# A change to a kernel

A Trainium2 kernel in raw Bass for eight cores. Each change is traced through the code before it is run; then its result is given, and at the end why.

## The inputs

From the reference program:

~~~python
kernel_name = 'mk_conv_preact_d4_conv_nchw1024_r4_341577'
~~~

The reference program's inputs, by name, type and shape, before any split over the cores:

~~~text
x: float32 [16, 256, 32, 32]
L0_conv_W: float32 [8, 32, 288]
L0_conv_b: float32 [8, 32]
L1_conv_weight: float32 [256, 256]
L1_conv_bias: float32 [256, 1]
L2_conv_w_qkv: float32 [768, 256]
L2_conv_w_lin: float32 [256, 256, 1, 1]
L2_conv_b_lin: float32 [256]
L3_conv_w_qkv: float32 [768, 256]
L3_conv_w_lin: float32 [256, 256, 1, 1]
L3_conv_b_lin: float32 [256]
~~~

## The kernel

This version passes the check below.

~~~python
from collections import namedtuple
from contextlib import ExitStack
import concourse.bass as bass
import numpy as np
from concourse import mybir
F32 = mybir.dt.float32
ALU = mybir.AluOpType
ACT = mybir.ActivationFunctionType
AX = mybir.AxisListType
CORES = 8
P = 128
ALL_B, C, HH, WW = 16, 256, 32, 32
B = ALL_B // CORES
N = HH * WW
CH = C // P
GN_EPS = 1e-5
CG = 32
GH = P // CG
K = 3
TAPS = K * K
PADW = WW + K - 1
ROWS = 16
PART = ROWS + K - 1
PIECES = CH * 2
HEADS, D = 16, 16
I = D // 2
TOK4 = N // C
SCALE = D ** -0.5
BANK = 512
U = C // P
Q, KEY = 0, 1
SQ = 32
TB = P // SQ
S = SQ // TB
TL = 2
TH = SQ // TL
A, Bs = 0, 1
EVENTS = [("conv0", 0), ("conv1", 0), ("conv0", 1), ("conv1", 1), (A, 0), (A, 1)]
EV = {e: i for i, e in enumerate(EVENTS)}
Tile = namedtuple("Tile", "layer batch j t")
TILES = [Tile(layer, b, j, (layer * B + b) * TOK4 + j) for layer in (A, Bs) for b in range(B) for j in range(TOK4)]
LAST = len(TILES) - 1
LAYER = B * TOK4
E_HALVES = ((D // 2, D), (0, D // 2))
ZEROS = 6
def tile(t):
    return TILES[t] if 0 <= t <= LAST else None
def quadrant(g, q):
    return g ^ (q // 2 | q % 2 << 1)
def ends(t):
    return t and t.layer == A and t.j == TOK4 - 1
def late_input(t):
    return t and t.layer == Bs and t.j == 0
def build(nc, xr, x, w0, w1, b1, wq, wl, bl, rope, y):
    ctx = ExitStack()
    with ctx:
        def sb(name, shape):
            return ctx.enter_context(nc.sbuf_tensor(name, shape, F32))
        def sem(name):
            return ctx.enter_context(nc.semaphore(name))
        X = sb("X", [P, B, CH, N])
        rope_sb = sb("rope_sb", [P, 2, TOK4, U, 2, D])
        b1_sb = sb("b1_sb", [P, CH])
        bl_sb = sb("bl_sb", [P, 2, CH])
        w0_sb = sb("w0_sb", [P, PIECES, TAPS + 1, CG])
        ones = sb("ones", [P, BANK])
        w1_sb = sb("w1_sb", [P, CH, C])
        wq_sb = sb("wq_sb", [P, 2, CH, 3 * C])
        wl_sb = sb("wl_sb", [P, 2, CH, C])
        ne = len(EVENTS)
        bn6 = sb("bn6", [P, ne, CH, TOK4, 6])
        stats = sb("stats", [P, ne, 2, SQ])
        folded = sb("folded", [P, ne, 3, SQ])
        group_mv = sb("group_mv", [P, ne, 2, TB])
        group_ve = sb("group_ve", [P, ne, TB])
        group_neg = sb("group_neg", [P, ne, TB])
        mhalf = sb("mhalf", [P, TB])
        group_norm = sb("group_norm", [P, ne, 2, TB])
        norm = sb("norm", [P, ne, 2, SQ])
        XR = [sb(f"XR{b}", [P, PIECES, PART, PADW]) for b in range(B)]
        x_bn6 = sb("x_bn6", [P, B, PIECES, 6])
        x_stats = sb("x_stats", [P, B, 2, 2, SQ])
        x_folded = sb("x_folded", [P, B, 2, 3, SQ])
        x_group_mv = sb("x_group_mv", [P, B, 2, TB])
        x_group_ve = sb("x_group_ve", [P, B, TB])
        x_group_neg = sb("x_group_neg", [P, B, TB])
        x_group_norm = sb("x_group_norm", [P, B, 2, TB])
        x_norm = sb("x_norm", [P, B, 2, 2, SQ])
        TS = sb("TS", [P, CH, N])
        XN = [sb(f"XN{b}", [P, CH, N]) for b in range(B)]
        RA, RB = ([[sb(f"{n}{w}{i}", [P, U, C]) for i in range(2)] for w in (Q, KEY)] for n in ("RA", "RB"))
        E = [sb(f"E{i}", [P, U, C]) for i in range(2)]
        peak = sb("peak", [P, 2, 2, U, HEADS])
        total, rtotal = (sb(n, [P, 2, U, HEADS]) for n in ("total", "rtotal"))
        o_rtotal = sb("o_rtotal", [P, 2, U * HEADS])
        KZ = [sb(f"KZ{i}", [P, D, U + 1, HEADS]) for i in range(2)]
        QZ = [sb(f"QZ{i}", [P, HEADS, U + 1, D]) for i in range(2)]
        KT = [sb(f"KT{i}", [P, TH, U * D, TL]) for i in range(2)]
        QT = [sb(f"QT{i}", [P, TH, U * HEADS, TL]) for i in range(2)]
        VT = [sb(f"VT{i}", [P, TH, D, TL]) for i in range(2)]
        o_sums = [sb(f"o_sums{i}", [P, D + 1, U * HEADS]) for i in range(2)]
        o_sb = [sb(f"o_sb{i}", [P, D, U, HEADS]) for i in range(2)]
        lin_sb = [sb(f"lin_sb{i}", [P, CH, C]) for i in range(2)]
        last_x = sb("last_x", [P, CH, C])
        V4 = sb("V4", [P, TB, TH, D, TL])
        C4 = sb("C4", [P, TB, TH, D + 1, TL])
        pairs = [ctx.enter_context(nc.psum_tensor(f"pair{i}", [P, U * BANK], F32)) for i in range(4)]
        banks = [pair[:, c * BANK:(c + 1) * BANK] for pair in pairs for c in range(2)]
        CV = [pairs[b * CH:(b + 1) * CH] for b in range(B)]
        L1 = [[(0, banks[0]), (BANK, banks[1]), (N, banks[2]), (N + BANK, banks[3][:, 0:C]), (N + BANK + C, banks[5][:, 0:C])],
              [(n * BANK, banks[4 + n]) for n in range(4)]]
        L1_ALL = [len(L1[0]), len(L1[0]) + len(L1[1])]
        QB, CT, SPARE, W = banks[2:6]
        OT = pairs[3]
        W_HALVES = (W, banks[0])
        q_bank = [SPARE if late_input(t) else QB for t in TILES]
        KV = pairs[0][:].rearrange("p (u w n) -> p u w n", u=U, w=2)
        xr_loaded = [[sem(f"xr_loaded{b}{q}") for q in range(PIECES)] for b in range(B)]
        x_loaded = [[sem(f"x_loaded{b}{m}") for m in range(CH)] for b in range(B)]
        w0_loaded, w1_loaded = sem("w0_loaded"), sem("w1_loaded")
        attn_loaded = [sem(f"attn_loaded{layer}") for layer in (A, Bs)]
        ones_done, half_done, counts_done, zeros_done = sem("ones_done"), sem("half_done"), sem("counts_done"), sem("zeros_done")
        x_bn_done, x_aggr_done, x_fold_done, x_mv_done = sem("x_bn_done"), sem("x_aggr_done"), sem("x_fold_done"), sem("x_mv_done")
        x_ve_done, x_neg_done, x_rstd_done, x_shift_done = sem("x_ve_done"), sem("x_neg_done"), sem("x_rstd_done"), sem("x_shift_done")
        x_norm_ready, x_normed_act, x_normed_dve = sem("x_norm_ready"), sem("x_normed_act"), sem("x_normed_dve")
        taps_done = sem("taps_done")
        ts_done = [sem(f"ts_done{m}") for m in range(CH)]
        res_done, res_pool = sem("res_done"), sem("res_pool")
        bn_done = [sem(f"bn_done{e}") for e in range(ne)]
        aggr_done, fold_done, mv_done = sem("aggr_done"), sem("fold_done"), sem("mv_done")
        ve_done, neg_done, rstd_done, shift_done, norm_ready = sem("ve_done"), sem("neg_done"), sem("rstd_done"), sem("shift_done"), sem("norm_ready")
        xn1_done, l1_done, l1_sum = sem("xn1_done"), sem("l1_done"), sem("l1_sum")
        xn_done, kv_done, q_done = sem("xn_done"), sem("kv_done"), sem("q_done")
        rot_done = (sem("rotq_done"), sem("rotk_done"))
        vt_done, v4_done = sem("vt_done"), sem("v4_done")
        add_done = (sem("addq_done"), sem("addk_done"))
        peak_done = (sem("peakq_done"), sem("peakk_done"))
        sub_done = (sem("subq_done"), sem("subk_done"))
        exp_done = (sem("expq_done"), sem("expk_done"))
        sum_done, rsum_done, div_done = sem("sum_done"), sem("rsum_done"), sem("div_done")
        o_turned, o_rsum = sem("o_turned"), sem("o_rsum")
        kt_done, qt_done = sem("kt_done"), sem("qt_done")
        ctx_half, ctx_sum, ctx_done, o_sum, o_done = sem("ctx_half"), sem("ctx_sum"), sem("ctx_done"), sem("o_sum"), sem("o_done")
        lin_done, w_done, out_done, last_out = sem("lin_done"), sem("w_done"), sem("out_done"), sem("last_out")
        last_x_done = sem("last_x_done")
        stored = [sem(f"stored{i}") for i in range(2)]
        block = ctx.enter_context(nc.Block())
        def quads(a):
            return a.rearrange("p (e g j) -> p e g j", g=TB, j=TOK4)
        def natural(a):
            return a.rearrange("p (e j g) -> p e g j", g=TB, j=TOK4)
        @block.sync
        def _(sp):
            def load_x(b, m):
                sp.dma_start(X[:, b, m, :], x[b, m * P:(m + 1) * P, :]).then_inc(x_loaded[b][m], 16)
            def after_tap(b, tap):
                sp.wait_ge(taps_done, b * (TAPS + 1) + tap + 1)
            def load_pieces(b):
                for q in range(PIECES):
                    sp.dma_start(XR[b][:, q].rearrange("p r c -> p (r c)"), xr[b, :, q, :]).then_inc(xr_loaded[b][q], 16)
            load_pieces(0)
            sp.dma_start(w0_sb[:], w0).then_inc(w0_loaded, 16)
            load_pieces(1)
            sp.wait_ge(x_norm_ready, 1)
            load_x(0, 0)
            after_tap(0, 1)
            load_x(0, 1)
            after_tap(0, 4)
            sp.dma_start(w1_sb[:], w1).then_inc(w1_loaded, 16)
            sp.dma_start(b1_sb[:], b1).then_inc(w1_loaded, 16)
            after_tap(0, 6)
            load_x(1, 0)
            after_tap(0, 9)
            load_x(1, 1)
            for m in range(CH):
                after_tap(1, 2 + 2 * m)
                sp.dma_start(wq_sb[:, A, m], wq[:, A, m]).then_inc(attn_loaded[A], 16)
            after_tap(1, 6)
            sp.dma_start(rope_sb[:], rope).then_inc(attn_loaded[A], 16)
            after_tap(1, 8)
            sp.dma_start(wl_sb[:, A], wl[:, A]).then_inc(attn_loaded[A], 16)
            sp.dma_start(bl_sb[:], bl).then_inc(attn_loaded[A], 16)
            sp.wait_ge(kv_done, 1)
            sp.dma_start(wq_sb[:, Bs], wq[:, Bs]).then_inc(attn_loaded[Bs], 16)
            sp.dma_start(wl_sb[:, Bs], wl[:, Bs]).then_inc(attn_loaded[Bs], 16)
            for t in TILES[:LAST]:
                if t.layer == Bs:
                    sp.wait_ge(out_done, t.t + 1)
                    sp.dma_start(y[t.batch, :, t.j * C:(t.j + 1) * C].rearrange("(m p) n -> p m n", p=P),
                                 lin_sb[t.t % 2][:]).then_inc(stored[t.t % 2], 16)
            t = TILES[LAST]
            for n, (a, b) in enumerate(E_HALVES):
                sp.wait_ge(last_out, n + 1)
                sp.dma_start(y[t.batch, :, t.j * C + a * HEADS:t.j * C + b * HEADS].rearrange("(m p) n -> p m n", p=P),
                             lin_sb[LAST % 2][:, :, a * HEADS:b * HEADS]).then_inc(stored[LAST % 2], 16)
            for i in range(2):
                sp.wait_ge(stored[i], 16 * (B * TOK4 // 2 + (len(E_HALVES) - 1) * (i == LAST % 2)))
        @block.tensor
        def _(pe):
            def grouped(b):
                pe.wait_ge(x_normed_act, (b + 1) * 2)
                pe.wait_ge(x_normed_dve, (b + 1) * 2)
                pe.wait_ge(w0_loaded, 16)
                for tap in range(TAPS + 1):
                    kh, kw = divmod(tap, K)
                    for q in range(PIECES):
                        m, c = divmod(q, 2)
                        for g in range(GH):
                            r = quadrant(g, q)
                            rows = slice(r * CG, (r + 1) * CG)
                            image = XR[b][rows, q, kh:kh + ROWS, kw:kw + WW] if tap < TAPS else ones[rows, :]
                            last = pe.matmul(CV[b][m][g * CG:(g + 1) * CG, c * BANK:(c + 1) * BANK], w0_sb[rows, q, tap, :],
                                             image, start=tap == 0, stop=tap == TAPS, tile_position=(r * CG, g * CG))
                    last.then_inc(taps_done, 1)
            def pointwise(b):
                for m in range(CH):
                    pe.wait_ge(ts_done[m], b + 1)
                for at, out in L1[b]:
                    mo, n = divmod(at, N)
                    if at == N + BANK + C:
                        pe.wait_ge(ts_done[0], B)
                        pe.wait_ge(ts_done[1], B)
                    for k in range(CH):
                        pe.wait_ge(xn1_done, b * CH + k + 1)
                        last = pe.matmul(out, w1_sb[:, k, mo * P:(mo + 1) * P],
                                         XN[b][:, k, n:n + out.shape[1]], start=k == 0, stop=k == CH - 1)
                    last.then_inc(l1_done, 1)
            def keep_clock(n, bank=SPARE):
                for _ in range(n):
                    pe.matmul(bank, ones[:, 0:P], ones[:], start=True, stop=True)
            pe.wait_ge(ones_done, 1)
            pe.wait_ge(xr_loaded[0][2], 16)
            keep_clock(6)
            for b in range(B):
                grouped(b)
            pe.wait_ge(w1_loaded, 32)
            pointwise(0)
            keep_clock(6)
            def q(t):
                if late_input(t):
                    pe.wait_ge(rot_done[KEY], t.t - 1)
                    keep_clock(2)
                pe.wait_ge(xn_done, t.t + 1)
                if t.t and not late_input(t):
                    pe.wait_ge(rot_done[Q], t.t)
                for u in range(U):
                    for k in range(CH):
                        tokens = XN[t.batch][:, k, t.j * C + u * P:t.j * C + (u + 1) * P].rearrange("p (r g) -> p g r", g=TB)
                        for g in range(TB):
                            last = pe.matmul(q_bank[t.t][g * SQ:(g + 1) * SQ, u * C:(u + 1) * C], tokens[:, g],
                                             wq_sb[:, t.layer, k, 0:C], start=k == 0, stop=k == CH - 1,
                                             tile_position=(0, g * SQ))
                last.then_inc(q_done, 1)
            def kv(t):
                pe.wait_ge(xn_done, t.t + 1)
                if t.t:
                    pe.wait_ge(rot_done[KEY], t.t)
                    pe.wait_ge(vt_done, t.t)
                for u in range(U):
                    for k in range(CH):
                        last = pe.matmul(pairs[0][:, u * BANK:(u + 1) * BANK],
                                         XN[t.batch][:, k, t.j * C + u * P:t.j * C + (u + 1) * P],
                                         wq_sb[:, t.layer, k, C:3 * C], start=k == 0, stop=k == CH - 1)
                last.then_inc(kv_done, 1)
            def context(t):
                if t.t:
                    pe.wait_ge(ctx_done, t.t)
                pe.wait_ge(v4_done, t.t + 1)
                pe.wait_ge(kt_done, t.t + 1)
                for s in range(S):
                    for cg in range(TB):
                        tok = s * TB + cg
                        out = CT[cg * SQ:(cg + 1) * SQ, s * TB * D:(s + 1) * TB * D].rearrange("p (b e) -> p b e", b=TB)
                        last = pe.matmul(out, KT[t.t % 2][:, tok // TL, :, tok % TL], V4[:, :, tok // TL, :, tok % TL],
                                         start=True, stop=True, tile_position=(0, cg * SQ))
                last.then_inc(ctx_sum, 1)
            def attend(t):
                if t.t:
                    pe.wait_ge(o_turned, t.t)
                else:
                    pe.wait_ge(l1_sum, L1_ALL[1])
                pe.wait_ge(qt_done, t.t + 1)
                pe.wait_ge(ctx_done, t.t + 1)
                if t.t == LAST:
                    pe.wait_ge(ctx_half, 1)
                for s in range(S):
                    for tb in range(TB):
                        tok = tb * S + s
                        at = s // (S // 2) * BANK + s % (S // 2) * TB * (D + 1)
                        out = OT[tb * SQ:(tb + 1) * SQ, at:at + TB * (D + 1)].rearrange("p (b e) -> p b e", b=TB)
                        last = pe.matmul(out, QT[t.t % 2][:, tok // TL, :, tok % TL], C4[:, :, tok // TL, :, tok % TL],
                                         start=True, stop=True, tile_position=(0, tb * SQ))
                last.then_inc(o_sum, 1)
            def linear(t):
                if t.t:
                    pe.wait_ge(w_done, t.t)
                pe.wait_ge(o_done, t.t + 1)
                for m in range(CH):
                    for u in range(U):
                        last = pe.matmul(W[:, m * C:(m + 1) * C], wl_sb[:, t.layer, u, m * P:(m + 1) * P],
                                         o_sb[t.t % 2][:, :, u, :], start=u == 0, stop=u == U - 1)
                last.then_inc(lin_done, 1)
            pe.wait_ge(attn_loaded[A], 16 * 5)
            first, second, third = TILES[0:3]
            kv(first)
            q(first)
            pointwise(1)
            kv(second)
            context(first)
            q(second)
            kv(third)
            attend(first)
            q(third)
            pe.wait_ge(attn_loaded[Bs], 16 * 2)
            for t in TILES[1:]:
                n2, p = tile(t.t + 2), tile(t.t - 1)
                context(t)
                linear(p)
                if t.t == LAST - 1:
                    keep_clock(2)
                if n2:
                    q(n2)
                attend(t)
                if t.t == LAST - 1:
                    keep_clock(3)
                elif t.t == LAST:
                    keep_clock(2)
                if n2:
                    kv(n2)
            def last_linear():
                t = TILES[LAST]
                pe.wait_ge(w_done, LAST)
                for n, (a, b) in enumerate(E_HALVES):
                    pe.wait_ge(o_done, LAST + 1 + n)
                    for m in range(CH):
                        for u in range(U):
                            last = pe.matmul(W_HALVES[n][:, m * P:(m + 1) * P], wl_sb[:, t.layer, u, m * P:(m + 1) * P],
                                             o_sb[LAST % 2][:, a:b, u, :], start=u == 0, stop=u == U - 1)
                    last.then_inc(lin_done, 1)
            last_linear()
        @block.scalar
        def _(act):
            def normalize_pieces(b):
                act.wait_ge(x_norm_ready, b + 1)
                for q in range(2):
                    m, c = divmod(q, 2)
                    inside = XR[b][:, q, 1 - c:1 - c + ROWS + 1, 1:1 + WW]
                    act.activation(inside, inside, ACT.Identity, bias=x_norm[:, b, c, 1, m:m + 1],
                                   scale=x_norm[:, b, c, 0, m:m + 1]).then_inc(x_normed_act, 1)
            def normalize(e, b, dst, src, m):
                return act.activation(dst, src, ACT.Identity, bias=norm[:, e, 1, m:m + 1], scale=norm[:, e, 0, m:m + 1])
            def pointwise_input(b):
                act.wait_ge(norm_ready, EV["conv0", b] + 1)
                for m in range(CH):
                    normalize(EV["conv0", b], b, XN[b][:, m, :], X[:, b, m, :], m).then_inc(xn1_done, 1)
            act.wait_ge(zeros_done, ZEROS)
            act.wait_ge(ones_done, 1)
            for g in range(TB):
                rows = slice(g * SQ, (g + 1) * SQ)
                act.activation(C4[rows, g, :, D, :], ones[rows, 0:SQ].rearrange("p (a b) -> p a b", b=TL), ACT.Copy)
            for b in range(B):
                normalize_pieces(b)
            pointwise_input(0)
            def attention_input(t):
                if t.layer == A:
                    act.wait_ge(l1_done, L1_ALL[t.batch])
                    e = EV["conv1", t.batch]
                else:
                    act.wait_ge(kv_done, t.t - LAYER + 1)
                    act.wait_ge(q_done, t.t - LAYER + 1)
                    e = EV[A, t.batch]
                act.wait_ge(norm_ready, e + 1)
                for m in range(CH):
                    last = normalize(e, t.batch, XN[t.batch][:, m, t.j * C:(t.j + 1) * C].rearrange("p (c g) -> p c g", g=TB),
                                     X[:, t.batch, m, :].rearrange("p (c j g) -> p j c g", j=TOK4, g=TB)[:, t.j], m)
                last.then_inc(xn_done, 1)
            def exp(t, w):
                act.wait_ge(sub_done[w], t.t + 1)
                if w == Q:
                    if t.t >= 2:
                        act.wait_ge(qt_done, t.t - 1)
                    out = QZ[t.t % 2][:, :, 0:U + 1:2, :].rearrange("p m u n -> p u m n")
                    act.activation(out, RA[w][t.t % 2][:].rearrange("p u (m n) -> p u m n", n=D), ACT.Exp).then_inc(exp_done[w], 1)
                else:
                    act.activation(E[t.t % 2][:], RA[w][t.t % 2][:], ACT.Exp).then_inc(exp_done[w], 1)
            def spread_v(t, squares):
                if squares[0] == 0:
                    if t.t:
                        act.wait_ge(ctx_sum, t.t)
                    act.wait_ge(vt_done, t.t + 1)
                for tb in squares:
                    rows = slice(tb * SQ, (tb + 1) * SQ)
                    last = act.activation(V4[rows, tb], VT[t.t % 2][rows], ACT.Copy)
                if squares[-1] == TB - 1:
                    last.then_inc(v4_done, 1)
            def spread_context(t):
                if t.t:
                    act.wait_ge(o_sum, t.t)
                act.wait_ge(ctx_sum, t.t + 1)
                for cg in range(TB if t.t < LAST else TB // 2):
                    rows = slice(cg * SQ, (cg + 1) * SQ)
                    last = act.activation(C4[rows, cg, :, 0:D].rearrange("p a e b -> p a b e"),
                                          CT[rows, :].rearrange("p (s b e) -> p b s e", s=S, b=TB),
                                          ACT.Copy, scale=SCALE)
                last.then_inc(ctx_done, 1)
            def leave_linear(t):
                if t.t >= 2:
                    act.wait_ge(out_done, t.t - 1)
                if t.t >= B * TOK4 + 2:
                    act.wait_ge(stored[t.t % 2], 16 * ((t.t - B * TOK4) // 2))
                act.wait_ge(lin_done, t.t + 1)
                for m in range(CH):
                    last = act.activation(lin_sb[t.t % 2][:, m, :], W[:, m * C:(m + 1) * C], ACT.Identity,
                                          bias=bl_sb[:, t.layer, m:m + 1])
                last.then_inc(w_done, 1)
            def soften(t):
                spread_v(t, (0, 1))
                exp(t, KEY)
                spread_v(t, (2, 3))
                exp(t, Q)
            for t in TILES[0:2]:
                attention_input(t)
            pointwise_input(1)
            for t in TILES[2:TOK4]:
                attention_input(t)
            act.wait_ge(zeros_done, ZEROS)
            act.wait_ge(attn_loaded[A], 16 * 5)
            soften(TILES[0])
            for t in TILES:
                n1, n2, n3, p = tile(t.t + 1), tile(t.t + 2), tile(t.t + 3), tile(t.t - 1)
                spread_context(t)
                if late_input(n2):
                    attention_input(n2)
                if n1:
                    soften(n1)
                if p:
                    leave_linear(p)
                if n3 and t.t and not late_input(n3):
                    attention_input(n3)
        @block.vector
        def _(dve):
            def gn_fold(e):
                counts = (TOK4, TOK4) if EVENTS[e][0] == A else (2, 3) if EVENTS[e] == ("conv1", 0) else (2, 2)
                dve.wait_ge(bn_done[e], sum(counts))
                for m in range(CH):
                    last = dve.bn_aggr(stats[:, e, :, m], bn6[:, e, m, 0:counts[m], :])
                last.then_inc(aggr_done, 1)
                dve.wait_ge(aggr_done, e + 1)
                dve.transpose(folded[:, e, 1:3], stats[:, e]).then_inc(fold_done, 1)
                dve.wait_ge(fold_done, e + 1)
                for g in range(TB):
                    last = dve.bn_aggr(group_mv[:, e, :, g], folded[:, e, :, g * 8:(g + 1) * 8].rearrange("p s c -> p c s"))
                last.then_inc(mv_done, 1)
                dve.wait_ge(mv_done, e + 1)
                dve.tensor_scalar(group_ve[:, e], group_mv[:, e, 1], GN_EPS, None, ALU.add).then_inc(ve_done, 1)
                dve.tensor_scalar(group_neg[:, e], group_mv[:, e, 0], -1.0, None, ALU.mult).then_inc(neg_done, 1)
            def gn_end(e):
                dve.wait_ge(shift_done, e + 1)
                dve.transpose(norm[:, e], group_norm[:, e].unsqueeze(3).to_broadcast([P, 2, TB, 8])).then_inc(norm_ready, 1)
            def gn(e):
                gn_fold(e)
                gn_end(e)
            def half_stats(e, b, m, c):
                dve.bn_stats(bn6[:, e, m, c, :], X[:, b, m, c * BANK:(c + 1) * BANK]).then_inc(bn_done[e], 1)
            low, high = slice(0, P // 2), slice(P // 2, P)
            swapped = ((low, high), (high, low))
            def x_fold(b):
                for q in range(PIECES):
                    m, c = divmod(q, 2)
                    dve.wait_ge(xr_loaded[b][q], 16)
                    dve.bn_stats(x_bn6[:, b, q, :], XR[b][:, q, 1:1 + ROWS, 1:1 + WW]).then_inc(x_bn_done, 1)
                    dve.wait_ge(x_bn_done, PIECES * b + q + 1)
                    dve.bn_aggr(x_stats[:, b, c, :, m], x_bn6[:, b, q:q + 1, :]).then_inc(x_aggr_done, 1)
                dve.wait_ge(x_aggr_done, PIECES * (b + 1))
                dve.transpose(x_folded[:, b, 0, 1:3], x_stats[:, b, 0])
                for here, there in swapped:
                    last = dve.transpose(x_folded[here, b, 1, 1:3], x_stats[there, b, 1])
                last.then_inc(x_fold_done, 1)
                dve.wait_ge(x_fold_done, b + 1)
                for g in range(TB):
                    last = dve.bn_aggr(x_group_mv[:, b, :, g],
                                       x_folded[:, b, :, :, g * 8:(g + 1) * 8].rearrange("p k s c -> p k c s"))
                last.then_inc(x_mv_done, 1)
                dve.wait_ge(x_mv_done, b + 1)
                dve.tensor_scalar(x_group_ve[:, b], x_group_mv[:, b, 1], GN_EPS, None, ALU.add).then_inc(x_ve_done, 1)
                dve.tensor_scalar(x_group_neg[:, b], x_group_mv[:, b, 0], -1.0, None, ALU.mult).then_inc(x_neg_done, 1)
            def x_gn_end(b):
                dve.wait_ge(x_shift_done, b + 1)
                dve.transpose(x_norm[:, b, 0], x_group_norm[:, b].unsqueeze(3).to_broadcast([P, 2, TB, 8]))
                for here, there in swapped:
                    last = dve.transpose(x_norm[there, b, 1], x_group_norm[here, b].unsqueeze(3).to_broadcast([P // 2, 2, TB, 8]))
                last.then_inc(x_norm_ready, 1)
            def normalize_pieces(b):
                dve.wait_ge(x_norm_ready, b + 1)
                for q in range(2, PIECES):
                    m, c = divmod(q, 2)
                    inside = XR[b][:, q, 1 - c:1 - c + ROWS + 1, 1:1 + WW]
                    dve.tensor_scalar(inside, inside, x_norm[:, b, c, 0, m:m + 1], x_norm[:, b, c, 1, m:m + 1],
                                      ALU.mult, ALU.add).then_inc(x_normed_dve, 1)
            def trade(b, m):
                if b:
                    dve.wait_ge(res_done, m + 1)
                dve.wait_ge(taps_done, (b + 1) * (TAPS + 1))
                dve.transpose(TS[:, m, :].rearrange("p (w o) -> p w o", w=WW),
                              CV[b][m][:].rearrange("p (h w) -> p w h", h=HH)).then_inc(ts_done[m], 1)
            def add_traded(b, m):
                dve.wait_ge(ts_done[m], b + 1)
                dve.wait_ge(x_loaded[b][m], 16)
                dve.tensor_tensor(X[:, b, m, :], X[:, b, m, :], TS[:, m, :], ALU.add).then_inc(res_done, 1)
            def conv0_stats(b, m):
                if b and m == 0:
                    dve.wait_ge(res_pool, 1)
                else:
                    dve.wait_ge(res_done, b + m + 1)
                for c in range(2):
                    half_stats(EV["conv0", b], b, m, c)
            def pointwise_sum(b, q):
                at, out = L1[b][q]
                m, n = divmod(at, N)
                now = X[:, b, m, n:n + out.shape[1]]
                dve.wait_ge(l1_done, b * L1_ALL[0] + q + 1)
                dve.scalar_tensor_tensor(out=now, in0=out, scalar=b1_sb[:, m:m + 1], in1=now,
                                         op0=ALU.add, op1=ALU.add).then_inc(l1_sum, 1)
            def pointwise_stats(b, q):
                at, out = L1[b][q]
                m, n = divmod(at, N)
                dve.wait_ge(l1_sum, b * L1_ALL[0] + q + 1)
                dve.bn_stats(bn6[:, EV["conv1", b], m, q - 2 * m, :], X[:, b, m, n:n + out.shape[1]]).then_inc(bn_done[EV["conv1", b]], 1)
            dve.wait_ge(counts_done, 3)
            for b in range(B):
                x_fold(b)
                x_gn_end(b)
                normalize_pieces(b)
            for m in range(CH):
                trade(0, m)
            for m in range(CH):
                add_traded(0, m)
            for m in range(CH):
                conv0_stats(0, m)
            gn(EV["conv0", 0])
            for m in range(CH):
                trade(1, m)
            def rotate(t, w):
                src = q_bank[t.t].rearrange("p (u n) -> p u n", u=U) if w == Q else KV[:, :, 0, :]
                ra, rb = RA[w][t.t % 2][:], RB[w][t.t % 2][:]
                cos, sin = (rope_sb[:, w, t.j, :, k, :] for k in range(2))
                if w == Q:
                    src, ra, rb = (a.rearrange("p u (h d) -> p u h d", d=D) for a in (src, ra, rb))
                    cos, sin = (a.unsqueeze(2).to_broadcast([P, U, HEADS, D]) for a in (cos, sin))
                    halves = [(slice(None), slice(None), slice(None), slice(x * I, (x + 1) * I)) for x in range(2)]
                else:
                    src, ra, rb = (a.rearrange("p u (d h) -> p u d h", d=D) for a in (src, ra, rb))
                    cos, sin = (a.unsqueeze(3).to_broadcast([P, U, D, HEADS]) for a in (cos, sin))
                    halves = [(slice(None), slice(None), slice(x * I, (x + 1) * I), slice(None)) for x in range(2)]
                x0, x1 = halves
                dve.wait_ge(q_done if w == Q else kv_done, t.t + 1)
                dve.tensor_tensor(ra, src, cos, ALU.mult)
                dve.tensor_tensor(rb[x0], src[x1], sin[x0], ALU.mult)
                dve.tensor_tensor(rb[x1], src[x0], sin[x1], ALU.mult).then_inc(rot_done[w], 1)
            def softmax_axis(a, w):
                return a[:].rearrange("p u (m n) -> p u m n", n=D)
            def peaks(t, w):
                dve.wait_ge(add_done[w], t.t + 1)
                dve.tensor_reduce(peak[:, t.t % 2, w], softmax_axis(RA[w][t.t % 2], w), AX.X, ALU.max).then_inc(peak_done[w], 1)
            def sums(t):
                dve.wait_ge(exp_done[KEY], t.t + 1)
                dve.tensor_reduce(total[:, t.t % 2], softmax_axis(E[t.t % 2], KEY), AX.X, ALU.add).then_inc(sum_done, 1)
                dve.wait_ge(sum_done, t.t + 1)
                dve.reciprocal(rtotal[:, t.t % 2], total[:, t.t % 2]).then_inc(rsum_done, 1)
            def transpose_v(t):
                if t.t >= 2:
                    dve.wait_ge(v4_done, t.t - 1)
                dve.transpose(VT[t.t % 2][:].rearrange("p a e b -> p e a b"),
                              KV[:, :, 1, :].rearrange("p u (e h) -> p e u h", e=D)).then_inc(vt_done, 1)
            def transpose_k(t):
                if t.t >= 2:
                    dve.wait_ge(ctx_sum, t.t - 1)
                dve.wait_ge(div_done, t.t + 1)
                for u in range(U):
                    last = dve.transpose(KT[t.t % 2][:, :, u * D:(u + 1) * D, :].rearrange("p a d b -> p d a b"),
                                         KZ[t.t % 2][:, :, u:u + 2, :])
                last.then_inc(kt_done, 1)
            def transpose_q(t):
                if t.t >= 2:
                    dve.wait_ge(o_sum, t.t - 1)
                dve.wait_ge(exp_done[Q], t.t + 1)
                for u in range(U):
                    last = dve.transpose(QT[t.t % 2][:, :, u * HEADS:(u + 1) * HEADS, :].rearrange("p a h b -> p h a b"),
                                         QZ[t.t % 2][:, :, u:u + 2, :])
                last.then_inc(qt_done, 1)
            def spread_last():
                t = TILES[LAST]
                dve.wait_ge(o_sum, LAST)
                dve.wait_ge(ctx_sum, LAST + 1)
                for cg in range(TB // 2, TB):
                    rows = slice(cg * SQ, (cg + 1) * SQ)
                    last = dve.tensor_scalar(C4[rows, cg, :, 0:D].rearrange("p a e b -> p a b e"),
                                             CT[rows, :].rearrange("p (s b e) -> p b s e", s=S, b=TB), SCALE, None, ALU.mult)
                last.then_inc(ctx_half, 1)
            def transpose_o(t):
                if t.t >= 2:
                    dve.wait_ge(o_done, t.t - 1)
                dve.wait_ge(o_sum, t.t + 1)
                out = o_sums[t.t % 2]
                half = TB * S // 2 * (D + 1)
                heads = OT[:].rearrange("p (k n) -> p k n", k=2)[:, :, 0:half].rearrange("p k (t e) -> p e k t", e=D + 1)
                dve.transpose(out[:].rearrange("p e (k t) -> p e k t", k=2), heads).then_inc(o_turned, 1)
                dve.wait_ge(o_turned, t.t + 1)
                dve.reciprocal(o_rtotal[:, t.t % 2], out[:, D]).then_inc(o_rsum, 1)
            def statistics(t):
                dve.wait_ge(out_done, t.t + 1)
                for m in range(CH):
                    dve.bn_stats(bn6[:, EV[A, t.batch], m, t.j, :], X[:, t.batch, m, t.j * C:(t.j + 1) * C]).then_inc(bn_done[EV[A, t.batch]], 1)
            dve.wait_ge(w1_loaded, 32)
            dve.wait_ge(attn_loaded[A], 16 * 5)
            for q in range(L1_ALL[0]):
                pointwise_sum(0, q)
                pointwise_stats(0, q)
            gn_fold(EV["conv1", 0])
            conv0_stats(1, 0)
            gn_end(EV["conv1", 0])
            add_traded(1, 1)
            conv0_stats(1, 1)
            gn_fold(EV["conv0", 1])
            gn_end(EV["conv0", 1])
            first, second = TILES[0:2]
            rotate(first, KEY)
            rotate(first, Q)
            transpose_v(first)
            peaks(first, KEY)
            peaks(first, Q)
            pointwise_sum(1, 0)
            pointwise_stats(1, 0)
            pointwise_sum(1, 1)
            sums(first)
            pointwise_stats(1, 1)
            pointwise_sum(1, 2)
            pointwise_sum(1, 3)
            transpose_k(first)
            transpose_q(first)
            rotate(second, KEY)
            pointwise_stats(1, 2)
            transpose_v(second)
            peaks(second, KEY)
            rotate(second, Q)
            pointwise_stats(1, 3)
            sums(second)
            peaks(second, Q)
            transpose_k(second)
            transpose_o(first)
            for t in TILES[1:]:
                n1, n2, pp = tile(t.t + 1), tile(t.t + 2), tile(t.t - 2)
                if n1:
                    rotate(n1, KEY)
                    if late_input(n2):
                        gn_end(EV[A, n2.batch])
                    rotate(n1, Q)
                    transpose_v(n1)
                    peaks(n1, KEY)
                transpose_q(t)
                if t.t == LAST:
                    spread_last()
                if n1:
                    peaks(n1, Q)
                    sums(n1)
                if t.t == 1:
                    gn_fold(EV["conv1", 1])
                    transpose_o(t)
                    transpose_k(n1)
                    gn_end(EV["conv1", 1])
                    continue
                if t.t < LAST:
                    transpose_o(t)
                if pp and pp.layer == A:
                    statistics(pp)
                if n1:
                    transpose_k(n1)
                if ends(pp):
                    gn_fold(EV[A, pp.batch])
            i = LAST % 2
            dve.wait_ge(o_sum, LAST + 1)
            dve.wait_ge(lin_done, LAST - 1)
            turned = ((D // 2, D + 1), (0, D // 2))
            half = TB * S // 2 * (D + 1)
            heads = OT[:].rearrange("p (k n) -> p k n", k=2)[:, :, 0:half].rearrange("p k (t e) -> p e k t", e=D + 1)
            for n, (a, b) in enumerate(E_HALVES):
                first, end = turned[n]
                dve.transpose(o_sums[i][:, first:end].rearrange("p e (k t) -> p e k t", k=2), heads[:, first:end]).then_inc(o_turned, 1)
                dve.wait_ge(o_turned, LAST + 1 + n)
                if n == 0:
                    dve.reciprocal(o_rtotal[:, i], o_sums[i][:, D]).then_inc(o_rsum, 1)
                    dve.wait_ge(o_rsum, LAST + 1)
                dve.tensor_tensor(o_sb[i][:, a:b].rearrange("p e u h -> p e (u h)"), o_sums[i][:, a:b],
                                  o_rtotal[:, i].unsqueeze(1).to_broadcast([P, b - a, U * HEADS]), ALU.mult).then_inc(o_done, 1)
            dve.wait_ge(stored[i], 16 * (B * TOK4 // 2 - 1))
            dve.wait_ge(last_x_done, 1)
            for n, (a, b) in enumerate(E_HALVES):
                dve.wait_ge(lin_done, LAST + 1 + n)
                out = slice(a * HEADS, b * HEADS)
                dve.tensor_tensor(lin_sb[i][:, :, out], W_HALVES[n][:, 0:CH * P].rearrange("p (m n) -> p m n", m=CH), last_x[:, :, out],
                                  ALU.add).then_inc(last_out, 1)
        @block.gpsimd
        def _(pool):
            pool.memset(ones[:], 1.0).then_inc(ones_done, 1)
            pool.memset(mhalf[:], -0.5).then_inc(half_done, 1)
            pool.memset(stats[:], 0.0).then_inc(counts_done, 1)
            pool.memset(x_stats[:], 0.0).then_inc(counts_done, 1)
            pool.memset(folded[:, :, 0], 1.0)
            pool.memset(x_folded[:, :, :, 0], 1.0).then_inc(counts_done, 1)
            for zeros in (*(z[:, :, 1, :] for z in KZ + QZ), V4[:], C4[:]):
                pool.memset(zeros, 0.0).then_inc(zeros_done, 1)
            def x_gn(b):
                pool.wait_ge(x_ve_done, b + 1)
                pool.tensor_tensor(x_group_norm[:, b, 0], x_group_ve[:, b], mhalf[:], ALU.pow).then_inc(x_rstd_done, 1)
                pool.wait_ge(x_rstd_done, b + 1)
                pool.wait_ge(x_neg_done, b + 1)
                pool.tensor_tensor(x_group_norm[:, b, 1], x_group_neg[:, b], x_group_norm[:, b, 0], ALU.mult).then_inc(x_shift_done, 1)
            def gn(e):
                pool.wait_ge(ve_done, e + 1)
                pool.tensor_tensor(group_norm[:, e, 0], group_ve[:, e], mhalf[:], ALU.pow).then_inc(rstd_done, 1)
                pool.wait_ge(rstd_done, e + 1)
                pool.wait_ge(neg_done, e + 1)
                pool.tensor_tensor(group_norm[:, e, 1], group_neg[:, e], group_norm[:, e, 0], ALU.mult).then_inc(shift_done, 1)
            def add_traded(b, m):
                pool.wait_ge(ts_done[m], b + 1)
                pool.wait_ge(x_loaded[b][m], 16)
                pool.tensor_tensor(X[:, b, m, :], X[:, b, m, :], TS[:, m, :], ALU.add).then_inc(res_pool, 1)
            pool.wait_ge(half_done, 1)
            for b in range(B):
                x_gn(b)
            gn(EV["conv0", 0])
            add_traded(1, 0)
            pool.wait_ge(zeros_done, ZEROS)
            for e in (EV["conv1", 0], EV["conv0", 1]):
                gn(e)
            shape = [P, U, HEADS, D]
            def rows(a):
                return a.rearrange("p u (m n) -> p u m n", n=D)
            def spread(a):
                return a.unsqueeze(3).to_broadcast(shape)
            def add(t, w):
                pool.wait_ge(rot_done[w], t.t + 1)
                ra = RA[w][t.t % 2][:]
                pool.tensor_tensor(ra, ra, RB[w][t.t % 2][:], ALU.add).then_inc(add_done[w], 1)
            def sub(t, w):
                pool.wait_ge(peak_done[w], t.t + 1)
                ra = rows(RA[w][t.t % 2][:])
                pool.tensor_tensor(ra, ra, spread(peak[:, t.t % 2, w]), ALU.subtract).then_inc(sub_done[w], 1)
            def divide_k(t):
                pool.wait_ge(rsum_done, t.t + 1)
                if t.t >= 2:
                    pool.wait_ge(kt_done, t.t - 1)
                i = t.t % 2
                pool.tensor_tensor(KZ[i][:, :, 0:U + 1:2, :].rearrange("p m u n -> p u m n"), rows(E[i][:]),
                                   spread(rtotal[:, i]), ALU.mult).then_inc(div_done, 1)
            def divide_o(t):
                if t.t >= 2:
                    pool.wait_ge(lin_done, t.t - 1)
                pool.wait_ge(o_rsum, t.t + 1)
                i = t.t % 2
                pool.tensor_tensor(o_sb[i][:].rearrange("p e u h -> p e (u h)"), o_sums[i][:, 0:D],
                                   o_rtotal[:, i].unsqueeze(1).to_broadcast([P, D, U * HEADS]), ALU.mult).then_inc(o_done, 1)
            def residual(t):
                pool.wait_ge(w_done, t.t + 1)
                if t.layer == A:
                    now = X[:, t.batch, :, t.j * C:(t.j + 1) * C]
                    last = pool.tensor_tensor(now, lin_sb[t.t % 2][:], now, ALU.add)
                else:
                    for m in range(CH):
                        out = quads(lin_sb[t.t % 2][:, m])
                        last = pool.tensor_tensor(out, out, natural(X[:, t.batch, m, t.j * C:(t.j + 1) * C]), ALU.add)
                last.then_inc(out_done, 1)
            def each(stage, t):
                for w in (KEY, Q):
                    stage(t, w)
            first = TILES[0]
            each(add, first)
            each(sub, first)
            divide_k(first)
            for t in TILES:
                n1, pp = tile(t.t + 1), tile(t.t - 2)
                if pp:
                    residual(pp)
                if t.t == 0:
                    add(n1, KEY)
                    sub(n1, KEY)
                    add(n1, Q)
                    divide_k(n1)
                    sub(n1, Q)
                    divide_o(t)
                elif n1:
                    each(add, n1)
                    each(sub, n1)
                    divide_k(n1)
                    if t.t == 1:
                        gn(EV["conv1", 1])
                    divide_o(t)
                    if ends(pp):
                        gn(EV[A, pp.batch])
            t = TILES[LAST]
            for m in range(CH):
                last = pool.tensor_scalar(quads(last_x[:, m]), natural(X[:, t.batch, m, t.j * C:(t.j + 1) * C]),
                                          bl_sb[:, t.layer, m:m + 1], None, ALU.add)
            last.then_inc(last_x_done, 1)
            residual(TILES[LAST - 1])
def kernel(x, L0_conv_W, L0_conv_b, L1_conv_weight, L1_conv_bias, L2_conv_w_qkv, L2_conv_w_lin, L2_conv_b_lin,
           L3_conv_w_qkv, L3_conv_w_lin, L3_conv_b_lin):
    import concourse.bacc as bacc
    from concourse.bass_utils import run_bass_kernel_spmd
    def halves(v):
        v = np.asarray(v)
        v = v.reshape(CH, P, -1).transpose(1, 0, 2)
        return np.ascontiguousarray(v[:, :, 0] if v.shape[2] == 1 else v)
    def quads(v, axis):
        return np.take(v, np.arange(v.shape[axis]).reshape(-1, TB, TOK4).transpose(0, 2, 1).reshape(-1), axis=axis)
    def qkv(w):
        q, k, v = np.asarray(w).reshape(HEADS, 3, D, C).transpose(1, 0, 2, 3)
        return halves(np.concatenate([a.reshape(C, C) for a in (q, k.transpose(1, 0, 2), v.transpose(1, 0, 2))]).T)
    def layers(of, *vs):
        return np.ascontiguousarray(np.stack([of(v) for v in vs], axis=1))
    tokens = np.arange(N, dtype=np.float32).reshape(U, P, TOK4).transpose(1, 2, 0)
    tokens = np.stack([tokens.reshape(SQ, TB, TOK4, U).transpose(1, 0, 2, 3).reshape(P, TOK4, U), tokens], axis=1)
    freq = (np.float32(1) / np.float32(10000) ** (np.arange(0, D, 2, dtype=np.float32) / np.float32(D))).astype(np.float32)
    angle = tokens[..., None] * freq
    cos, sin = np.cos(angle), np.sin(angle)
    rope = np.stack([np.concatenate([cos, cos], axis=-1), np.concatenate([-sin, sin], axis=-1)], axis=-2).astype(np.float32)
    def turned(parts):
        return np.stack([np.concatenate([parts[q][quadrant(r, q)] for r in range(GH)]) for q in range(PIECES)], axis=1)
    w0 = np.asarray(L0_conv_W).reshape(CH, GH, CG, CG, TAPS).transpose(0, 1, 3, 4, 2)
    bias = np.zeros((CH, GH, CG, 1, CG), np.float32)
    bias[:, :, 0, 0, :] = np.asarray(L0_conv_b).reshape(CH, GH, CG)
    w0 = quads(np.concatenate([w0, bias], axis=3), 4)
    w0 = turned([w0[q // 2] for q in range(PIECES)])
    def pieces(image):
        image = np.pad(image, ((0, 0), (1, 1), (1, 1))).reshape(CH, GH, CG, PADW, PADW)
        rows = [image[q // 2, :, :, q % 2 * ROWS:q % 2 * ROWS + PART] for q in range(PIECES)]
        return turned(rows).reshape(P, PIECES, PART * PADW)
    shared = {
        "w0": np.ascontiguousarray(w0),
        "w1": halves(np.asarray(L1_conv_weight).T), "b1": halves(np.asarray(L1_conv_bias).reshape(C)),
        "wq": layers(qkv, quads(np.asarray(L2_conv_w_qkv).reshape(HEADS, 3 * D, C), 0), L3_conv_w_qkv),
        "wl": layers(lambda w: halves(np.asarray(w).reshape(C, C).T), L2_conv_w_lin, L3_conv_w_lin),
        "bl": layers(halves, L2_conv_b_lin, L3_conv_b_lin),
        "rope": np.ascontiguousarray(rope),
    }
    images = np.asarray(x).reshape(CORES, B, C, HH, WW)
    maps = [{"xr": np.stack([pieces(image) for image in images[core]]),
             "x": np.ascontiguousarray(quads(images[core].reshape(B, C, N), 2)), **shared} for core in range(CORES)]
    nc = bacc.Bacc("TRN2", target_bir_lowering=False, num_devices=1)
    args = [nc.dram_tensor(n, a.shape, mybir.dt.from_np(a.dtype), kind="ExternalInput").ap() for n, a in maps[0].items()]
    y = nc.dram_tensor("y", (B, C, N), F32, kind="ExternalOutput").ap()
    build(nc, *args, y)
    r = run_bass_kernel_spmd(nc, maps, core_ids=list(range(CORES)))
    return np.concatenate([r.results[core]["y"] for core in range(CORES)]).reshape(ALL_B, C, HH, WW)
~~~

## The check

Each version is built for the chip and then run in the instruction-level simulator with its race detector on. The run must end, and the outputs must be finite and agree with the reference within bounds. A version can fail by a data race, a semaphore race, a deadlock, NaN or inf, wrong values, a read of memory that it has not written, or a refusal by the build. The simulator fills memory that was never written with NaN and refuses most reads of bytes that still belong to an earlier tile. The race detector takes semaphore waits and drains, with what follows from them, as order. Queue order serves between TensorE's matmuls and transposes, except in the row-tile case below; on another engine it does not order a compute instruction's write after an earlier compute instruction's read, whatever the distance. It also counts as data races, when nothing orders them, two engines on one PSUM bank and 32-partition quadrant, reads included; two matmuls from different row tiles of one tiling mode into one bank and quadrant; and two Pool instructions in which different Q7 cores both read or both write the same 16 partitions, the cores being counted from each operand's start partition. A wait on an engine's compute instruction covers its earlier compute instructions. Most reads of SBUF or PSUM bytes last written under another tensor's name are refused, padding included.

## Change 1, to the kernel above

~~~diff
--- before.py
+++ after.py
@@ -41,6 +41,7 @@
 TILES = [Tile(layer, b, j, (layer * B + b) * TOK4 + j) for layer in (A, Bs) for b in range(B) for j in range(TOK4)]
 LAST = len(TILES) - 1
 LAYER = B * TOK4
+LAST_SQUARES = TB - 1
 E_HALVES = ((D // 2, D), (0, D // 2))
 ZEROS = 6
 def tile(t):
@@ -142,7 +143,7 @@
         kt_done, qt_done = sem("kt_done"), sem("qt_done")
         ctx_half, ctx_sum, ctx_done, o_sum, o_done = sem("ctx_half"), sem("ctx_sum"), sem("ctx_done"), sem("o_sum"), sem("o_done")
         lin_done, w_done, out_done, last_out = sem("lin_done"), sem("w_done"), sem("out_done"), sem("last_out")
-        last_x_done = sem("last_x_done")
+        last_x_done, last_o = sem("last_x_done"), sem("last_o")
         stored = [sem(f"stored{i}") for i in range(2)]
         block = ctx.enter_context(nc.Block())
         def quads(a):
@@ -315,7 +316,8 @@
             for t in TILES[1:]:
                 n2, p = tile(t.t + 2), tile(t.t - 1)
                 context(t)
-                linear(p)
+                if t.t < LAST:
+                    linear(p)
                 if t.t == LAST - 1:
                     keep_clock(2)
                 if n2:
@@ -324,14 +326,14 @@
                 if t.t == LAST - 1:
                     keep_clock(3)
                 elif t.t == LAST:
-                    keep_clock(2)
+                    linear(p)
                 if n2:
                     kv(n2)
             def last_linear():
                 t = TILES[LAST]
                 pe.wait_ge(w_done, LAST)
                 for n, (a, b) in enumerate(E_HALVES):
-                    pe.wait_ge(o_done, LAST + 1 + n)
+                    pe.wait_ge(last_o, n + 1)
                     for m in range(CH):
                         for u in range(U):
                             last = pe.matmul(W_HALVES[n][:, m * P:(m + 1) * P], wl_sb[:, t.layer, u, m * P:(m + 1) * P],
@@ -397,7 +399,7 @@
                 if t.t:
                     act.wait_ge(o_sum, t.t)
                 act.wait_ge(ctx_sum, t.t + 1)
-                for cg in range(TB if t.t < LAST else TB // 2):
+                for cg in range(TB if t.t < LAST else LAST_SQUARES):
                     rows = slice(cg * SQ, (cg + 1) * SQ)
                     last = act.activation(C4[rows, cg, :, 0:D].rearrange("p a e b -> p a b e"),
                                           CT[rows, :].rearrange("p (s b e) -> p b s e", s=S, b=TB),
@@ -592,7 +594,7 @@
                 t = TILES[LAST]
                 dve.wait_ge(o_sum, LAST)
                 dve.wait_ge(ctx_sum, LAST + 1)
-                for cg in range(TB // 2, TB):
+                for cg in range(LAST_SQUARES, TB):
                     rows = slice(cg * SQ, (cg + 1) * SQ)
                     last = dve.tensor_scalar(C4[rows, cg, :, 0:D].rearrange("p a e b -> p a b e"),
                                              CT[rows, :].rearrange("p (s b e) -> p b s e", s=S, b=TB), SCALE, None, ALU.mult)
@@ -669,12 +671,14 @@
                     transpose_k(n1)
                     gn_end(EV["conv1", 1])
                     continue
-                if t.t < LAST:
+                if t.t < LAST - 1:
                     transpose_o(t)
                 if pp and pp.layer == A:
                     statistics(pp)
                 if n1:
                     transpose_k(n1)
+                if t.t == LAST - 1:
+                    transpose_o(t)
                 if ends(pp):
                     gn_fold(EV[A, pp.batch])
             i = LAST % 2
@@ -691,7 +695,7 @@
                     dve.reciprocal(o_rtotal[:, i], o_sums[i][:, D]).then_inc(o_rsum, 1)
                     dve.wait_ge(o_rsum, LAST + 1)
                 dve.tensor_tensor(o_sb[i][:, a:b].rearrange("p e u h -> p e (u h)"), o_sums[i][:, a:b],
-                                  o_rtotal[:, i].unsqueeze(1).to_broadcast([P, b - a, U * HEADS]), ALU.mult).then_inc(o_done, 1)
+                                  o_rtotal[:, i].unsqueeze(1).to_broadcast([P, b - a, U * HEADS]), ALU.mult).then_inc(last_o, 1)
             dve.wait_ge(stored[i], 16 * (B * TOK4 // 2 - 1))
             dve.wait_ge(last_x_done, 1)
             for n, (a, b) in enumerate(E_HALVES):
~~~

### Trace

**Step 1. The hunks.** P=128 and TB=4, so LAST_SQUARES=3. With B=2 and TOK4=4 there are 16 tiles, so LAST=15 and LAYER=8.
1. `LAST_SQUARES` is a new constant.
2. `last_o` is a new semaphore.
3. PE skips `linear(14)` before `attend(15)`.
4. PE runs `linear(14)` after `attend(15)`, in place of two clock matmuls on SPARE. `last_linear` waits on `last_o` 1 and 2.
5. ACT's last `spread_context` covers CT/C4 squares 0 to 2.
6. DVE's `spread_last` covers square 3.
7. DVE's `transpose_o(14)` goes after `transpose_k(15)`.
8. DVE's last two o_sb writes increment `last_o`, not `o_done`.

**Step 2. Squares of the last context.** Does every C4 square still get written, and by one engine only? ACT's range(3) takes rows 0–31, 32–63 and 64–95; DVE's range(3, 4) takes rows 96–127. The union is all four, with no overlap. Both engines read CT (bank 3) at once, but ACT in quadrants 0–2 and DVE in quadrant 3. The Trainium skill, "PSUM — Partial Sum Buffer", forbids two engines on one bank and quadrant at a time and allows different quadrants of a bank. The split falls exactly on a quadrant edge.

The loop leaves `last` bound, so `last.then_inc(ctx_half, 1)` still fires once. `attend(15)` waits `ctx_done` 16 and `ctx_half` 1, which covers both writers. Overwriting C4 needs `attend(14)` finished: DVE has `wait_ge(o_sum, LAST)` (15), ACT `wait_ge(o_sum, t.t)` (15). CT being complete is `ctx_sum` 16 on both. Operand legality: DVE `tensor_scalar` has one PSUM input at partition 96 and an fp32 SBUF output at partition 96.

**Step 3. The move of transpose_o(14): a cycle?** DVE at t=14 now runs `transpose_q(14)`, `peaks(15, Q)`, `sums(15)`, `transpose_k(15)`, `transpose_o(14)`. `transpose_k(15)` waits `ctx_sum` 14 and `div_done` 16. The sixteenth `div_done` comes from Pool's `divide_k(15)`, in its iteration 14, which stands before `divide_o(14)` there. Does Pool need `transpose_o(14)` before reaching it? Its iteration 13 ends with `divide_o(13)`, needing `o_rsum` 14 from `transpose_o(13)`, which keeps its old place. Iteration 14 starts with `residual(12)`, waiting `w_done` 13, from `leave_linear(12)` in ACT's iteration 13 after `linear(12)` in PE's iteration 13. Then add and sub need `rot_done` 16 and `peak_done` 16, all earlier on DVE. `divide_k(15)` needs `rsum_done` 16 (from `sums(15)`) and `kt_done` 14.

`sums(15)` needs `exp_done[KEY]` 16 from ACT's `soften(15)`, which follows `spread_context(14)`; that needs `o_sum` 14 and `ctx_sum` 15, i.e. `context(14)` on PE. Nothing on this path asks for `o_turned` 15 or `o_rsum` 15. There is no cycle.

**Step 4. OT and o_sums around the move.** Can `attend(15)` overwrite OT before it is turned? It has `wait_ge(o_turned, t.t)`, 15, and the fifteenth increment is `transpose_o(14)`. PE may now run `context(15)` while DVE reads OT; context writes bank 3 and OT is banks 6–7. `transpose_o(14)` waits `o_done` 13, so the earlier reads of o_sums[0] and o_rtotal[0] by `divide_o(12)` are finished, and `o_sum` 15.

**Step 5. linear(14) after attend(15).** `attend(15)` needs `o_turned` 15, `qt_done` 16, `ctx_done` 16 and `ctx_half` 1. For `ctx_done` 16 ACT must pass `leave_linear(13)` in iteration 14, which waits `lin_done` 14: `linear(13)`, in PE's iteration 14, guarded by `t.t < LAST` with 14 < 15, so still there. ACT's `leave_linear(14)` comes after `spread_context(15)`, so it never blocks the attend. `qt_done` 16 needs `exp_done[Q]` 16, in `soften(15)`, before `leave_linear(13)`.

Then `linear(14)` waits `w_done` 14 (`leave_linear(13)`) and `o_done` 15. Pool runs `divide_o` for tiles 0 to 14, exactly 15 increments. `divide_o(14)` waits `lin_done` 13 and `o_rsum` 15, both already available. The product goes to bank 5 while DVE reads banks 6–7.

**Step 6. o_done against last_o.** Could the moved `linear(14)` be released by DVE's final increments rather than Pool's? Those go to `last_o` now, so `o_done` has one incrementing engine and 15 means tile 14. Are any `o_done` waits above 15 left? `linear` asks at most 15 and `transpose_o` at most 13; `last_linear` uses `last_o` 1 and 2, which DVE supplies once per half. None is stranded.

**Step 7. DVE's tail.** It waits `o_sum` 16 and `lin_done` 14. With i=1 it overwrites o_sums[1], o_rtotal[1] and o_sb[1]. Their former users are `divide_o(13)` and `linear(13)`; `lin_done` 14 is `linear(13)`, which itself waited `o_done` 14. `linear(14)` reads o_sb[0], so running alongside is harmless. Read-after-write inside the tail is held by `o_turned` 16 and 17 and `o_rsum` 16.

**Step 8. last_linear and the final adds.** Half 0 overwrites bank 5: `wait_ge(w_done, LAST)`, 15, means `leave_linear(14)` has read it. Half 1 writes bank 0, last read by DVE's `rotate(15, KEY)` and `transpose_v(15)`; `last_o` is incremented later on DVE, and such a wait covers earlier instructions. `lin_done` reaches 15 at `linear(14)`, then 16 and 17, matching DVE's `LAST + 1 + n`. While DVE reads bank 5 for half 0, PE writes bank 0.

**Step 9. ACT, Pool and SP at the end.** `leave_linear(14)` waits `out_done` 13 and `stored[0]` 48: stores of tiles 8, 10 and 12, the last after `residual(12)`. Pool's `residual(14)` waits `w_done` 15, then SP stores tile 14 at `out_done` 15, then the two halves at `last_out`. DVE's wait on `stored[1]` 48 is tiles 9, 11 and 13, and does not depend on tile 14. Everything ends.

**Step 10. The removed clock matmuls.** They wrote SPARE (bank 4) with no increment. SPARE is read for q only at tiles 8 and 12, so no wait or data goes with them. About ninety semaphores in all stay below the 256 on the core, of which some are reserved.

**Step 11. Weighing.** No fault was found. The riskiest new access is PE's late `linear(14)` read of o_sb[0] beside DVE's tail; the separate `last_o` together with `pe.wait_ge(o_done, t.t + 1)` at 15 closes it. The uneven context split is closed by the quadrant boundary at partition 96 and by `ctx_half`. The forecast is a pass.

Verdict before the run: it passes the check (chance of passing: 95 in 100).

### Result

The version passed the check. It also gave the right result on a Trainium2 chip.

## Why change 1 passed

A near version failed with a semaphore race:

~~~text
SemaphoreRace: DVE (I-3289) increments semaphore 179:o_done from 15 to 16 and is not ordered after PE (I-2102)'s wait for it >= 15, which can be met by Pool (I-3605) (incremented it to 15) and also by this update: on hardware the wait may pass after either.
~~~

From that version to this one:

~~~diff
--- before.py
+++ after.py
@@ -144,5 +144,5 @@
         ctx_half, ctx_sum, ctx_done, o_sum, o_done = sem("ctx_half"), sem("ctx_sum"), sem("ctx_done"), sem("o_sum"), sem("o_done")
         lin_done, w_done, out_done, last_out = sem("lin_done"), sem("w_done"), sem("out_done"), sem("last_out")
-        last_x_done = sem("last_x_done")
+        last_x_done, last_o = sem("last_x_done"), sem("last_o")
         stored = [sem(f"stored{i}") for i in range(2)]
         block = ctx.enter_context(nc.Block())
@@ -334,5 +334,5 @@
                 pe.wait_ge(w_done, LAST)
                 for n, (a, b) in enumerate(E_HALVES):
-                    pe.wait_ge(o_done, LAST + 1 + n)
+                    pe.wait_ge(last_o, n + 1)
                     for m in range(CH):
                         for u in range(U):
@@ -696,5 +696,5 @@
                     dve.wait_ge(o_rsum, LAST + 1)
                 dve.tensor_tensor(o_sb[i][:, a:b].rearrange("p e u h -> p e (u h)"), o_sums[i][:, a:b],
-                                  o_rtotal[:, i].unsqueeze(1).to_broadcast([P, b - a, U * HEADS]), ALU.mult).then_inc(o_done, 1)
+                                  o_rtotal[:, i].unsqueeze(1).to_broadcast([P, b - a, U * HEADS]), ALU.mult).then_inc(last_o, 1)
             dve.wait_ge(stored[i], 16 * (B * TOK4 // 2 - 1))
             dve.wait_ge(last_x_done, 1)
~~~

The fragile place is the moved `linear(14)`. It waits `o_done >= 15`, meaning Pool's `divide_o(14)` has written `o_sb[0]`. It now runs after `attend(15)`, whose `o_sum` count of 16 releases DVE's tail.

Before its products, that tail waits on other engines only for `o_sum` 16 and `lin_done` 14 (`linear(13)`); neither orders it after `divide_o(14)` or after PE's wait. In the near version its two products also incremented `o_done`. With Pool still at 14, a DVE increment could bring the count to 15 and release PE before `o_sb[0]` was written. The message names that pair: DVE's update from 15 to 16 against PE's wait for 15, which Pool's increment or this one can meet.

Here the products use `.then_inc(last_o, 1)` and `last_linear` waits `pe.wait_ge(last_o, n + 1)`. Pool's 15 `divide_o` calls are then the only `o_done` increments, so 15 means tile 14. The deciding rule comes from the check and the message: a wait must not be meetable by different unordered increments.

The starting kernel also has DVE increment `o_done`, but there `linear(14)` precedes `attend(15)` on PE, so the `o_sum` 16 wait orders those increments after PE's wait. On the chip this version gave the right result; no chip run of the near version is shown.

The trace in hindsight. The forecast was right. Step 6 decided it: it asked whether DVE's final increments could release the moved `linear(14)`, and closed that with `last_o`, leaving Pool's 15 increments alone on `o_done`. Step 5 supplied the new order, and step 7 the tail's wait on `lin_done` 14, which does not cover tile 14.

The pass settles, for the simulator, the three-to-one context split and the later `transpose_o(14)`; the chip's right result is separate evidence for the whole version. No step rested on left-out lines.

To carry over. When a consumer is moved past the instruction that releases another engine, check whether that engine increments the semaphore the consumer waits on; if its increments are no longer ordered after the wait, nor after the increments the wait counts, the count no longer names one producer.
